# A change to a kernel

A Trainium2 kernel in raw Bass. Each change is traced through the code before it is run; then its result is given, and at the end why.

## The inputs

From the reference program:

~~~python
kernel_name = 'mk_sandwich_d2_jaxref_r8_a6b464'
~~~

The reference program's inputs, by name, type and shape:

~~~text
L0_attn_x: float32 [8, 256, 256]
L0_attn_Wq: float32 [256, 256]
L0_attn_Wk: float32 [256, 256]
L0_attn_Wv: float32 [256, 256]
L0_attn_Wo: float32 [256, 256]
L0_ffn_Wr: float32 [64, 256]
L0_ffn_router_bias: float32 [64]
L0_ffn_affinity: float32 [64, 4]
L0_ffn_te_W1: float32 [128, 256]
L0_ffn_te_b1: float32 [128]
L0_ffn_te_W2: float32 [4, 128]
L0_ffn_te_b2: float32 [4]
L0_ffn_Wg: float32 [64, 256, 64]
L0_ffn_Wu: float32 [64, 256, 64]
L0_ffn_Wd: float32 [64, 64, 256]
L0_ffn_Sg: float32 [2, 256, 256]
L0_ffn_Su: float32 [2, 256, 256]
L0_ffn_Sd: float32 [2, 256, 256]
L1_attn_Wq: float32 [128, 256]
L1_attn_Wk: float32 [128, 256]
L1_attn_Wv: float32 [256, 256]
L1_attn_Wog: float32 [256, 256]
L1_attn_Wig: float32 [8, 256]
L1_attn_big: float32 [8]
L1_attn_Wfg: float32 [8, 256]
L1_attn_bfg: float32 [8]
L1_attn_gamma: float32 [8, 32]
L1_attn_Wout: float32 [256, 256]
L1_ffn_w_gate: float32 [256, 1024]
L1_ffn_w_up: float32 [256, 1024]
L1_ffn_w_down: float32 [1024, 256]
~~~

## The kernel

This version passes the check below. Parts that the changes do not touch are left out, as marked.

~~~python
from contextlib import ExitStack
import numpy as np
import concourse.bass as bass
from concourse import mybir
ALU = mybir.AluOpType
ACT = mybir.ActivationFunctionType
AXX = mybir.AxisListType.X
F32 = mybir.dt.float32
F32R = mybir.dt.float32r
BF16 = mybir.dt.bfloat16
F16 = mybir.dt.float16
U32 = mybir.dt.uint32
P = 128
NB, T, D = 8, 256, 256
# ... lines 15 to 19 left out
H0, HD0 = 16, 16
# ... lines 21 to 44 left out
def build(nc, io, out):
    ctx = ExitStack()
    with ctx:
# ... lines 48 to 51 left out
        SS = ctx.enter_context(nc.psum_tensor("S", [P, 2048], F32))
        S = [SS[:, i * 512:(i + 1) * 512] for i in range(4)]
# ... lines 54 to 70 left out
        best0 = sb("best0", [P, H0, 3])
        onesr = sb("onesr", [P, 2, 2 * HD0])
# ... lines 73 to 86 left out
            def view(shape, dt=F32):
                n = int(np.prod(shape[1:]))
                words = n if dt in (F32, U32) else (n + 1) // 2
                v = arena[0:shape[0], at[0]:at[0] + words]
                at[0] += words
                assert at[0] * 4 <= nbytes, (name, at[0] * 4)
                if dt != F32:
                    v = v.bitcast(dt)
                if len(shape) == 3:
                    v = v.rearrange("p (a b) -> p a b", b=shape[2])
                if len(shape) == 4:
                    v = v.rearrange("p (a b c) -> p a b c", b=shape[2], c=shape[3])
                return v
# ... lines 100 to 102 left out
        view, rewind = views("attn_w", 29 * 1024)
        wq0 = view([P, KC, H0 * HD0])
        wk0 = view([P, KC, H0 * HD0])
# ... lines 106 to 111 left out
        rewind()
        comb = view([P, NT, E])
        rank = view([P, NT, E])
        rmask = view([P, NT, E])
        maskb = view([P, E, NT], BF16)
        maskt = rmask.rearrange("p i e -> p (i e)")[:, 0:NT * E // 2].bitcast(BF16).rearrange("p (i e) -> p i e", e=E)
        top = view([P, NT, 8])
        rZ = view([P, NT])
        rS = view([P, NT])
        rewind()
        values16 = view([P, E, NT], F16)
        view([P, NT, E])
        marks, mark = (view([P, E, NT], F16) for _ in range(2))
        rewind()
        ab = view([P, 4, 512])
        c1 = view([P, 1, 512], BF16)
        c2 = view([P, 2, 512], BF16)
        c3 = view([P, 3, 512], BF16)
        tallies = [view([P, 512], BF16) for _ in range(2)]
        rewind()
        view([P, NT, D])
        wr = view([P, KC, E])
        wq1 = view([P, KC, 256])
        wk1 = view([P, KC, 256])
        wv1 = view([P, KC, D])
        wog1 = view([P, KC, D])
        wo1 = view([P, KC, D])
        gam = view([P, KC])
        wgates = view([P, KC, 32 + H1])
        big = view([H1, 1])
        bfg = view([H1, 1])
        big15 = view([H1, 1])
        bfg15 = view([H1, 1])
        raw = sb("raw", [P, RING, BW])
        parts = sb("parts", [P, NI * 2 * BW + 4096], F32R)
        wpart = parts[:, 0:NSH * 2 * BW].rearrange("p (a k w) -> p a k w", a=NSH, k=2)
        hp = parts[:, NSH * 2 * BW:NSH * 2 * BW + 4096].rearrange("p (m k t) -> p m k t", m=4, k=2)
        sel1 = parts[:, NI * 2 * BW + 2048:NI * 2 * BW + 3072].rearrange("p (h t) -> p h t", h=H1)
        gA = parts[:, NI * 2 * BW + 3072:NI * 2 * BW + 3072 + T]
        words = [0]
        def in_parts(n):
            words[0] += 2 * KC * n
            return parts[:, words[0] - 2 * KC * n:words[0]].rearrange("p (k c w) -> p k c w", k=2, c=KC)
        wq_p, wk_p, wv_p, wo_p, xn_p, z_p = (in_parts(n) for n in (512, 512, D, D, T, T))
        qk_at = parts[:, NI * 2 * BW - 4096:]
        qm0, kh0, kl0 = (parts[:, 8192 + i * 2048:10240 + i * 2048].rearrange("p (b g t) -> p b g t", b=2, g=4)
                         for i in range(3))
        qh0, nmh, nm0, selc = (parts[:, 14336 + i * T:14592 + i * T] for i in range(4))
        q1, k1 = (qk_at[:, 4096 + i * 1024:4096 + (i + 1) * 1024].rearrange("p (k g t) -> p k g t", k=2, g=2)
                  for i in range(2))
        lastw = parts[:, 0:NI * 2 * BW].rearrange("p (n k w) -> p n k w", n=NI, k=2)
        hsp = parts[:, NI * 2 * BW:].rearrange("p (k j t) -> p k j t", k=2, j=4)
        te1 = sb("te1", [P, KC, P])
        te_b1 = sb("te_b1", [P, 1])
        te2 = sb("te2", [P, ND])
        te_b2 = sb("te_b2", [NB, ND])
        aff = sb("aff", [ND, E])
        rbias = sb("rbias", [P, E])
        lg_all = sb("lg_all", [P, NT, E])
        xmT = sb("xmT", [P, KC, NB])
        view, rewind = views("work", 42 * 1024)
        xn = view([P, 2, D])
        xnT = view([P, KC, T])
        tmp = view([P, 2, D])
        vpad = [view([P, 2, H0, 2 * HD0]) for _ in range(2)]
        pt = [view([P, 2, 384]) for _ in range(6)]
        nmx = view([P, 2, P])
        rinv = view([P, T])
        zf = view([P, T])
        xn2T = view([P, KC, T])
        rewind()
        sgl = [view([P, 512]) for _ in range(2)]
        hf = [view([P, 512]) for _ in range(2)]
        rsel = view([P, NT, E])
        tdx = view([ND, NB, P])
        dom = view([P, NB, E])
        topi = view([P, NT, 8], U32)
        rmx = view([P, NT])
        row = view([P, NT, TOPK])
        row_sum = view([P, NT, TOPK])
        row_hi = view([P, NT, TOPK], F16)
        row_lo = view([P, NT, TOPK], F16)
        at_lo, at_hi = ([view([P, 4, XB * TOPK], F16).rearrange("p i (x k) -> p i x k", k=TOPK) for _ in range(2)]
                        for _ in range(2))
        nblk = view([P, E])
        upto = view([P, E])
        slot0 = view([P, E])
        past = view([P, E])
        ebcol = view([P, 1])
        shst = [view([P, 512]) for _ in range(2)]
        lg = lg_all[:]
        rewind()
        more_weights = view([P, 4, 512]).rearrange("p a b -> p (a b)")
        more_weights = [more_weights[:, 0:BW], more_weights[:, BW:2 * BW],
                        lg_all[:].rearrange("p i e -> p (i e)")[:, 0:BW]]
        xg = view([P, RING, 2 * D]).rearrange("p n (b d) -> p n b d", b=2)
        xT = view([P, 2, 2 * D]).rearrange("p n (b c t) -> p n b c t", b=2, c=KC)
        yflat = view([P, RING, 2 * D])
        ysb = yflat.rearrange("p n (b h d) -> p n b h d", b=2, h=2)
        gat1 = yflat.rearrange("p (t n) (k d) -> p t (n k) d", t=2, d=D)
        sgx = view([P, 2, 2 * P])
        hx = view([P, 2, 2 * P])
        sum1, tmp0 = sgx, hx
        rewind()
        view([P, 4, 512])
        tmp2 = view([P, 2, D])
        hb = view([P, 8, 512])
        rewind()
        view([P, 2, D])
        view([P, KC, T])
        view([P, 2, D])
        v1 = view([P, 2, H1, DV1 + 1])
        eo = view([P, 2, D])
        gi = view([H1, T])
        gf = view([H1, T])
        gls = view([H1, T])
        gF = view([H1, T])
        gm = view([H1, T])
        gAf = view([H1, T])
        gG = view([H1, T])
        ones1 = view([H1, T])
        gcol = view([P, 2, H1])
        em = view([P, 2, H1])
        dec = [view([P, 384]) for _ in range(2)]
        wt = [view([P, 384]) for _ in range(4)]
        den = view([P, 2, H1])
        hn = view([P, 2, D])
        hc = view([P, 2, D])
        sq = hn
# ... lines 241 to 258 left out
        names = """x_in x_more w_qk w_a w_te w_raw0 w_raw1 w_raw2 w_raw3 w_ffn w_c pool_c const_done
            ln_mv ln_rs
            a_xn a_xt a_xtc a_qk a_q a_k a_vps a_v a_sc a_mx a_nmx a_nmt a_nmh a_nm a_st a_exp a_cut a_pv a_zn a_ztc a_y
            a_wh a_wl a_xtl a_ztl a_yr a_xn2 a_x2t a_x2c a_xall a_xlo a_xm a_lg a_lgc
# ... lines 263 to 278 left out
        ln_at = {what: 3 * NB + i for i, what in enumerate(ln_order)}
# ... lines 280 to 290 left out
        def head_pairs(w):
            return w.rearrange("p c (n r e) -> p (c n) r e", r=2, e=HD0)
        def head_rows(w):
            return w.rearrange("p c (n e) -> p (c n) e", e=HD0)
        def twice(w):
            return head_rows(w).unsqueeze(2).to_broadcast([P, KC * H0, 2, HD0])
# ... lines 297 to 303 left out
        def _(sp):
# ... lines 305 to 354 left out
            for half in range(2):
                sp.wait_ge(s["e_dn"], XPAIR)
                if half:
                    sp.wait_ge(s["f_wl"], NSH + RING)
                sp.dma_start(raw[:], io["ffn"][half * RING:(half + 1) * RING].rearrange("n p w -> p n w")
# ... lines 360 to 371 left out
        def _(pool):
# ... lines 373 to 377 left out
            def causal(b, u):
                p = pt[(8 * b + u) % 6]
                pool.wait_ge(s["a_exp"], 8 * b + u + 1)
                for half in range(2):
                    diagonal = p[:, :, 2 * half * P:(2 * half + 1) * P]
# ... lines 383 to 399 left out
            for v in vpad:
# ... lines 401 to 407 left out
            pool.memset(onesr[:], 0.0)
# ... lines 409 to 413 left out
            for k in range(2):
                pool.memset(onesr[:, k, k * HD0:(k + 1) * HD0], 1.0)
# ... lines 416 to 517 left out
                    denominators(0, cp)
                    head_event(0, cp)
                    gathers(3)
                    continue
                ln_event(ln_at["out", b - 1], cp)
                if more:
                    gather_rows(b + 3, (2, 3))
                ln_event(ln_at["res", b - 1], cp)
                if more:
                    gather_rows(b + 3, (4,))
                if b + 2 < NB:
                    ln_event(ln_at["moe", b + 2], cp)
                denominators(b, cp)
                head_event(b, cp)
                if more:
                    gather_rows(b + 3, (5, 6, 7))
                    shared_row(b + 3)
            base += 4 * NB
            for i in range(STEPS + 4):
                u, n = divmod(i, NI)
                if i == 5:
                    ln_event(ln_at["out", NB - 1], cp)
                if i == 6:
                    ln_event(ln_at["res", NB - 1], cp)
                if i < STEPS and u and n in (5, 6):
                    ln_event(base + 2 * (u - 1) + n - 5, cp)
            ln_event(base + 2 * (NUNIT - 1), cp, 4)
        @block.scalar
        def _(act):
            def input_copy(b):
                act.wait_ge(s["a_xt"], b + 1)
                act.activation(xn_p[:, 0], halves(O), ACT.Copy).then_inc(s["a_xtc"], 1)
            def query_copies(b, g):
                act.wait_ge(s["a_qk"], 4 * b + g + 1)
                act.activation(qh0, O[:, 0:T], ACT.Copy)
                act.activation(kh0[:, b % 2, g, :], O[:, T:2 * T], ACT.Copy).then_inc(s["a_q"], 1)
            def maxima_copy(b):
                act.wait_ge(s["a_nmt"], b + 1)
                act.activation(nmh, Z[:, 0:T], ACT.Copy).then_inc(s["a_nmh"], 1)
            def exponentials(b, u):
                n = 8 * b + u
                act.wait_ge(s["a_st"], n + 1)
                if n >= 6:
                    act.wait_ge(s["a_pv"], (n - 6) // 4 + 1)
                at = 512 * turned_banks(b, u)
                act.activation(pt[n % 6], SS[:, at:at + 1024].rearrange("p (r x) -> p r x", r=2)[:, :, 0:384], ACT.Exp
                               ).then_inc(s["a_exp"], 1)
            def output_copy(b, c):
                act.wait_ge(s["a_zn"], 2 * b + c + 1)
                act.activation(z_p[:, 0, c, :], zf, ACT.Copy).then_inc(s["a_ztc"], 1)
            def next_input_copies(b):
                act.wait_ge(s["a_x2t"], b + 1)
                if b:
                    act.wait_ge(s["a_xm"], b)
                act.activation(xn2T, halves(O), ACT.Copy).then_inc(s["a_x2c"], 1)
                act.activation(xr[:, 0, :, b * T:(b + 1) * T], halves(O), ACT.Copy).then_inc(s["a_xall"], 1)
            def attention(i):
                now, nxt, prev = 0 <= i < NB, 0 <= i + 1 < NB, 0 <= i - 1 < NB
                if now:
                    maxima_copy(i)
                if nxt:
                    query_copies(i + 1, 1)
# ... lines 580 to 590 stand in the diff
                    if 0 <= i + 2 < NB and u == 6:
                        query_copies(i + 2, 0)
                    if now and u == 7:
                        output_copy(i, 0)
            act.wait_ge(s["w_qk"], 32)
            for w, wp, scale in ((wq0, wq_p, 0.25), (wk0, wk_p, 1.0)):
                act.activation(head_pairs(wp[:, 0]), twice(w), ACT.Copy, scale=scale).then_inc(s["a_wh"], 1)
            def high_weights(j):
                act.wait_ge(s[f"w_raw{j}"], 16)
                act.activation(wpart[:, j, 0, :], raw[:, j, :], ACT.Copy).then_inc(s["f_wh"], 1)
            for i in range(-2, NB + 2):
                attention(i)
                if i == -2:
                    act.wait_ge(s["w_a"], 48)
                    for w, wp in ((wv0, wv_p), (wo0, wo_p)):
                        act.activation(wp[:, 0], w, ACT.Copy).then_inc(s["a_wh"], 1)
                if i == NB - 1:
                    act.wait_ge(s["a_vps"], NB)
                    for j in range(NSH - 1):
                        high_weights(j)
            act.wait_ge(s["t_mm"], 1)
            act.wait_ge(s["w_te"], 96)
            act.activation(h1T[:], S[3][:, 0:NB], ACT.Gelu, bias=te_b1[:, 0:1], scale=1.0 / T).then_inc(s["t_act"], 1)
            high_weights(NSH - 1)
            def hidden_unit(n):
                act.wait_ge(s["f_g"], n + 1)
                if n >= 2:
                    act.wait_ge(s["f_h"], n - 1)
                act.activation(sgl[n % 2], S[n % 2][:], ACT.Silu).then_inc(s["f_sg"], 1)
                if n == 0:
                    act.wait_ge(s["t_vec"], 1)
                    act.activation(td[:], tl[:], ACT.Exp).then_inc(s["t_act"], 1)
                act.wait_ge(s["f_h"], n + 1)
                act.activation(hp[:, n % 4, 0, :], hf[n % 2], ACT.Copy).then_inc(s["f_hh"], 1)
            def shared_rows(q):
                act.wait_ge(s["f_blk"], q + 1)
                for k in (2 * q, 2 * q + 1):
                    if k >= 2:
                        act.wait_ge(s[f"sh_o{k % 2}"], 16 * (k // 2))
                    act.activation(shst[k % 2], (T0, T1, Z, O)[k % 4], ACT.Copy).then_inc(s["f_rows"], 1)
            def masks_by_tile():
                act.wait_ge(s["r_mask"], 1)
                act.activation(maskt, maskb.rearrange("p e i -> p i e"), ACT.Copy).then_inc(s["r_mask"], 1)
            def token_marks(c):
                act.wait_ge(s["r_hot"], 2 * c + 1)
                for i in range(4):
                    last = act.activation(at_hi[c % 2][:, i].rearrange("p x k -> p (x k)"),
                                          at_hi[c % 2][:, i].rearrange("p x k -> p (x k)"), ACT.Copy,
                                          scale=rowid[:, 4 * c + i, 0:1])
                last.then_inc(s["r_oh"], 1)
            for n in range(AHEAD):
                hidden_unit(n)
                if n == 5:
                    masks_by_tile()
                if n in (6, 10):
                    shared_rows((n - 6) // 4)
                if n == 10:
                    token_marks(0)
            for c in range(1, 4):
                token_marks(c)
            shared_rows(2)
            def expert_inputs(i):
# ... lines 653 to 761 left out
                if i % 4 == 0 and i:
                    act.wait_ge(s["d_cmp"], i // 4)
                act.activation(ab[:, i % 4, :], hb[:, i % 8, :], ACT.Abs).then_inc(s["d_abs"], 1)
            def high_hidden(i):
                act.wait_ge(s["d_hs"], i + 1)
                if i >= 4:
                    act.wait_ge(s["d_dn"], i - 3)
                act.activation(hsp[:, 0, i % 4, :], hb[:, i % 8, :], ACT.Copy).then_inc(s["d_hh"], 1)
            silu(0)
            for i in range(STEPS + 3):
                if i < STEPS:
                    magnitudes(i)
                if i >= 3 and i % 4 != 3:
                    high_hidden(i - 3)
                if i == 2:
                    head_rows_copy(NB)
                if i + 1 < STEPS:
                    silu(i + 1)
                if i == 9:
                    final_input_copy(NB - 1)
                if i >= 3 and i % 4 == 3:
                    high_hidden(i - 3)
            act.wait_ge(s["ln_rs"], LAST_LN)
            for t in range(2):
                last = act.activation(hb[:, 0, t * D:(t + 1) * D], LAST_ROWS[1][:, t * D:(t + 1) * D], ACT.Copy,
                                      scale=rstd[:, 2 + t:3 + t])
            last.then_inc(s["d_y"], 1)
        @block.tensor
        def _(pe):
            def transposes(src, bank):
                for t in range(2):
                    for c in range(KC):
                        last = pe.transpose(bank[:, c * T + t * P:c * T + (t + 1) * P], src[:, t, c * P:(c + 1) * P],
                                            ident[:])
                return last
            def project(dst, lhs, rhs, t):
                for c in range(KC):
                    last = pe.matmul(dst, lhs[:, c, t * P:(t + 1) * P], rhs[:, c, :], start=(c == 0), stop=(c == KC - 1))
                return last
            for n in ("a_xall", "c_xall"):
                pe.sem_inc(s[n], 1)
            def input_transposes(b):
                pe.wait_ge(s["a_xn"], b + 1)
                if b:
                    pe.wait_ge(s["a_q"], 4 * b)
                    pe.wait_ge(s["a_k"], 4 * b)
                transposes(xn, O).then_inc(s["a_xt"], 1)
            def three(dst, a, b, start, stop):
                pe.matmul(dst, a(0), b(0), start=start, stop=False, skip_group_check=True)
                pe.matmul(dst, a(0), b(1), start=False, stop=False, skip_group_check=True)
                return pe.matmul(dst, a(1), b(0), start=False, stop=stop, skip_group_check=True)
            def project_parts(dst, lhs, rhs, t):
                for c in range(KC):
                    last = three(dst, lambda k: lhs[:, k, c, t * P:(t + 1) * P], lambda k: rhs[:, k, c, :],
                                 c == 0, c == KC - 1)
                return last
            M = (SS[:, 0:1024], TT)
            def project_qk(b, g):
                if g == 0:
                    pe.wait_ge(s["a_xtl"], b + 1)
                else:
                    pe.wait_ge(s["a_q"], 4 * b + g)
# ... lines 824 to 829 stand in the diff
                    for c in range(KC):
                        last = three(O[:, o:o + T], lambda k: w[:, k, c, g * P:(g + 1) * P],
                                     lambda k: xn_p[:, k, c, :], c == 0, c == KC - 1)
                last.then_inc(s["a_qk"], 1)
            def project_v(b):
                pe.wait_ge(s["a_q"], 4 * b + 2)
# ... lines 836 to 843 stand in the diff
            def cover(dst, mask, n):
                pe.matmul(dst, identb[:], bc(mask[:].unsqueeze(1), [P, n, P]), start=True, stop=False,
                          skip_group_check=True)
            def diagonals(bank, mask):
                cover(bank[:, 0:512].rearrange("p (h t) -> p h t", t=T)[:, :, 0:P], mask, 2)
            def scores(nb, b, u):
                if nb is not None:
                    pe.wait_ge(s["a_k"], 4 * nb + (u ^ 1) // 2 + 1)
                    if 8 * nb + u >= 2:
                        pe.wait_ge(s["a_mx"], 8 * nb + u - 1)
                if nb is not None:
                    for r in range(2):
                        diagonals(M[u % 2][:, r * 512:(r + 1) * 512], mask_ts)
                def plain(r, late):
                    g, j = (u ^ 1) // 2, 2 * ((u ^ 1) % 2) + r
                    rows = slice(32 * j, 32 * j + 32)
                    bank = M[u % 2][:, r * 512:(r + 1) * 512]
                    dst, to, fro = (bank[:, P:3 * P], slice(P, T), slice(0, T))
                    if not late:
                        dst, to, fro = bank[:, 0:P], slice(0, P), slice(0, P)
                    return pe.matmul(dst, qm0[rows, nb % 2, g, to], kh0[rows, nb % 2, g, fro], start=False, stop=True,
                                     skip_group_check=True)
                def turned(r, half, k):
                    g, j = u // 2, 2 * (u % 2) + r
                    rows = slice(32 * j, 32 * j + 32)
                    side = (kh0, kl0)[k][rows, b % 2, g, half * P:(half + 1) * P] if k < 2 else                         bc(selc[rows, 2 * u + r:2 * u + r + 1], [32, P])
                    top = (qm0[rows, b % 2, g, :] if k < 2 else nm0[rows, :])[:, half * P:T]
                    bank = S[turned_banks(b, u) + r]
                    return pe.matmul(bank[:, 2 * half * P:(2 + half) * P], side, top,
                                     start=k == 0 and half == 0, stop=k == 2,
                                     skip_group_check=True)
                for late in (True, False):
                    if nb is not None:
                        for r in range(2):
                            last = plain(r, late)
                if nb is not None:
                    last.then_inc(s["a_sc"], 1)
                if b is not None:
                    if u == 0:
                        pe.wait_ge(s["a_nm"], b + 1)
                    pe.wait_ge(s["a_exp"], 8 * b + u - (b == NB - 1 and u > 0))
                    if b == NB - 1 and u == 1:
                        pe.wait_ge(s["a_mx"], 8 * NB)
                    for k in range(3):
                        for half in range(2):
                            for r in range(2):
                                last = turned(r, half, k)
                    last.then_inc(s["a_st"], 1)
            def maxima_rows(b):
                pe.wait_ge(s["a_nmx"], b + 1)
                if b:
                    pe.wait_ge(s["a_zn"], 2 * b - 1)
                for t in range(2):
                    last = pe.transpose(Z[:, t * P:(t + 1) * P], nmx[:, t, :], ident[:])
                last.then_inc(s["a_nmt"], 1)
            def values(b, c):
                pe.wait_ge(s["a_cut"], 8 * b + 4 * c + 4)
                pe.wait_ge(s["a_v"], b + 1)
                if c and b + 1 < NB:
                    pe.wait_ge(s["a_nm"], b + 2)
                elif c:
                    pe.wait_ge(s["a_zn"], 2 * b + 1)
                elif b:
                    pe.wait_ge(s["a_yr"], b)
                for r in range(2):
                    for half in range(2):
                        for what in range(2):
                            for u in range(4):
                                p = pt[(8 * b + 4 * c + u) % 6][:, r, (2 * half) * P:(2 + half) * P]
                                side = onesr[:, r, :] if what else vpad[b % 2][:, half, 8 * c + 2 * u + r, :]
                                last = pe.matmul(Z[32 * u:32 * u + 32, what * T + half * P:(what + 1) * T], side, p,
                                                 start=(r == 0 and half == 0 and what == 0), stop=True,
                                                 skip_group_check=True)
                last.then_inc(s["a_pv"], 1)
            def project_out(b):
                pe.wait_ge(s["a_ztl"], 2 * b + 2)
                if b == 0:
                    pe.wait_ge(s["a_wl"], 4)
                for t in range(2):
                    last = project_parts(Z[:, t * D:(t + 1) * D], z_p, wo_p, t)
# ... lines 924 to 929 stand in the diff
                    pe.wait_ge(s["a_k"], last_group)
                else:
                    pe.wait_ge(s["a_lgc"], b)
                transposes(xn_all[:, 2 * b:2 * b + 2, :], O).then_inc(s["a_x2t"], 1)
            def router_logits(b):
                pe.wait_ge(s["a_xall"], b + 2)
                if b == 0:
                    pe.wait_ge(s["w_a"], 48)
                if b + 3 < NB:
                    pe.wait_ge(s["a_q"], 4 * (b + 3) + 3)
                    pe.wait_ge(s["a_k"], 4 * (b + 3) + 3)
                for t in range(2):
                    last = project(O[:, t * E:(t + 1) * E], xn2T, wr, t)
                last.then_inc(s["a_lg"], 1)
            def attention(i):
                now, nxt, prev = 0 <= i < NB, 0 <= i + 1 < NB, 0 <= i - 1 < NB
                if now:
                    maxima_rows(i)
# ... lines 948 to 961 stand in the diff
                        router_logits(i - 2)
                    if 0 <= i + 2 < NB and u == 5:
                        input_transposes(i + 2)
                    if now and u == 5:
                        values(i, 0)
                    if 0 <= i + 2 < NB and u == 6:
                        project_qk(i + 2, 0)
                if 0 <= i + 2 < NB:
                    project_qk(i + 2, 1)
            input_transposes(0)
            pe.wait_ge(s["a_wl"], 2)
            project_qk(0, 0)
            project_qk(0, 1)
            pe.wait_ge(s["const_done"], 1)
            for i in range(-1, NB + 2):
                attention(i)
            pe.wait_ge(s["a_exp"], 8 * NB)
            pe.wait_ge(s["a_mx"], 8 * NB)
            pe.wait_ge(s["a_lgc"], NB)
            pe.wait_ge(s["a_xm"], NB)
            pe.wait_ge(s["w_te"], 96)
            for c in range(KC):
                last = pe.matmul(S[3][:, 0:NB], te1[:, c, :], xmT[:, c, :], start=(c == 0), stop=(c == KC - 1))
            last.then_inc(s["t_mm"], 1)
            def task_logits():
                pe.wait_ge(s["t_act"], 1)
                pe.matmul(S[3][0:NB, 0:ND], h1T[:], te2[:], start=True, stop=True).then_inc(s["t_mm"], 1)
            def task_rows():
                pe.wait_ge(s["t_vec"], 2)
                pe.transpose(S[3][0:ND, 0:NB], td[:], ident[0:NB, 0:NB]).then_inc(s["t_mm"], 1)
            def domains():
                pe.wait_ge(s["t_vec"], 3)
                for i in range(NB):
                    last = pe.matmul(S[3][:, i * E:(i + 1) * E], tdx[:, i, :], aff[:], start=True, stop=True)
                last.then_inc(s["t_mm"], 1)
            def expert_counts():
                pe.wait_ge(s["r_mask"], 2)
                for i in range(NT):
                    last = pe.matmul(S[3][:, 0:E], onesb[:], maskt[:, i, :], start=(i == 0), stop=(i == NT - 1))
                last.then_inc(s["r_tot"], 1)
            def ranks(k):
                pe.wait_ge(s["r_used"], k + 1)
                ranks_of = S[3][:].rearrange("p (i e) -> p i e", e=E)
                for j in range(8 * k + 8):
                    n = min(8, 8 * k + 7 - j)
                    if j >= 8 * k:
                        last = pe.matmul(ranks_of[:, j - 8 * k, :], cumb[:], maskt[:, j, :], start=(j == 0), stop=(n == 0),
                                         skip_group_check=True)
                    if n:
                        pe.matmul(ranks_of[:, 8 - n:8, :], onesb[:], bc(maskt[:, j:j + 1, :], [P, n, E]),
                                  start=(k == 1 and j == 0), stop=False, skip_group_check=True)
                last.then_inc(s["r_tot"], 1)
            def block_table():
                pe.wait_ge(s["r_ebc"], 1)
                pe.wait_ge(s["r_used"], 3)
                pe.transpose(S[3][0:1, 0:XB], ebcol, ident[:]).then_inc(s["r_ebT"], 1)
            def block_rows(c):
                pe.wait_ge(s["r_oh"], c + 1)
                pe.wait_ge(s["r_hot"], 2 * c + 2)
                if c == 0:
                    pe.wait_ge(s["r_eb"], 1)
# ... lines 1023 to 1027 left out
            pe.wait_ge(s["a_xall"], NB + 1)
# ... lines 1029 to 1110 left out
            def expert_down(i):
# ... lines 1112 to 1114 left out
                for b in range(2):
                    for half in range(2):
                        r0, o = 64 * half, b * EW + 2 * P
                        last = pe.matmul(Y[i % 2][:, half * 512 + b * P:half * 512 + (b + 1) * P],
# ... lines 1119 to 1264 left out
                if i == 0:
                    pe.wait_ge(s["c_hv"], NB)
                if i == NI:
                    pe.wait_ge(s["c_xall"], NB + 1)
                if n == 0 and u >= 2:
                    pe.wait_ge(s["d_x"], u - 1)
                rows_down((u + 1) % 2, lambda k: hsp[:, k, n % 4, :], lambda k: lastw[:, n, k, 2 * KC * P:BW],
                          n == 0, n == NI - 1).then_inc(s["d_dn"], 1)
            for i in range(STEPS + 5):
                if 2 <= i < STEPS:
                    hidden(i)
                if i == 2:
                    head_rows(NB)
                if i == 4:
                    output_rows(NB)
                if i == 9:
                    final_input_transposes(NB - 1)
                if i >= 5:
                    down2(i - 5)
        @block.vector
        def _(dve):
            def ln_stats(srcs, event, ch):
                ln_moments(srcs, ch)
                dve.wait_ge(s["ln_rs"], event + 1)
            def ln_moments(srcs, ch):
                for t, src in enumerate(srcs):
                    last = dve.bn_stats(st[:, t, :], src)
                ch(last)
                for t in range(2):
                    last = dve.bn_aggr(mv[:, t, :], st[:, t, :])
                last.then_inc(s["ln_mv"], 1)
            def ln_apply(dsts, srcs):
                for t, (dst, src) in enumerate(zip(dsts, srcs)):
                    last = dve.tensor_scalar(dst, src, mv[:, t, 0:1], rstd[:, t:t + 1], ALU.subtract, ALU.mult)
                return last
            def tile(i):
                return x_sb[:, bass.ds(i, 1), :].squeeze(1)
            ch = Chain(dve, s["cha"])
            ln_count = [0]
            def moments(srcs):
                ln_count[0] += 1
                ln_moments(srcs, ch)
            def moments_ready():
                dve.wait_ge(s["ln_rs"], ln_count[0])
            def input_stats(b):
                if b == 1:
                    dve.wait_ge(s["x_more"], 16)
                moments([tile(2 * b + t) for t in range(2)])
            def input_norm(b):
                moments_ready()
                if b:
                    dve.wait_ge(s["a_xt"], b)
                ln_apply([xn[:, t, :] for t in range(2)], [tile(2 * b + t) for t in range(2)]).then_inc(s["a_xn"], 1)
            def input_low(b):
                dve.wait_ge(s["a_xtc"], b + 1)
                dve.tensor_tensor(xn_p[:, 1], halves(O), xn_p[:, 0], ALU.subtract).then_inc(s["a_xtl"], 1)
            def key_copies(b, g):
                dve.wait_ge(s["a_q"], 4 * b + g + 1)
                dve.scalar_tensor_tensor(qm0[:, b % 2, g, :], qh0, negm[:, 0:1], O[:, 0:T], ALU.mult, ALU.add)
                dve.tensor_tensor(kl0[:, b % 2, g, :], O[:, T:2 * T], kh0[:, b % 2, g, :], ALU.subtract
                                  ).then_inc(s["a_k"], 1)
            def value_copy(b):
                dve.wait_ge(s["a_vps"], b + 1)
                for k in range(2):
                    last = dve.tensor_copy(
                        vpad[b % 2][:, :, k::2, k * HD0:(k + 1) * HD0].rearrange("p t h e -> p (t h) e"),
                        O[:].rearrange("p (t h r e) -> p (t h) r e", t=2, r=2, e=HD0)[:, :, k, :])
                last.then_inc(s["a_v"], 1)
            def maxima(b, u):
                h = 2 * (u ^ 1)
                pair = (SS[:, 0:1024], TT[:])[u % 2].rearrange("p (r x) -> p r x", r=2)
                dve.wait_ge(s["a_sc"], 8 * b + u + 1)
                dve.tensor_reduce(best0[:, h:h + 2, :], pair[:, :, 0:3 * P].rearrange("p r (k x) -> p r k x", x=P), AXX,
                                  ALU.max, negate=True).then_inc(s["a_mx"], 1)
            def spread_maxima(b):
                dve.wait_ge(s["a_mx"], 8 * b + 8)
                ch(dve.tensor_tensor(best0[:, :, 1], best0[:, :, 1], best0[:, :, 2], ALU.min))
                dve.tensor_copy(nmx.rearrange("p t (n h) -> p t n h", h=H0),
                                bc(best0[:, :, 0:2].rearrange("p h t -> p t h").unsqueeze(2), [P, 2, P // H0, H0])
                                ).then_inc(s["a_nmx"], 1)
            def maxima_low(b):
                dve.wait_ge(s["a_nmh"], b + 1)
                dve.scalar_tensor_tensor(nm0, nmh, negm[:, 0:1], Z[:, 0:T], ALU.mult, ALU.add).then_inc(s["a_nm"], 1)
            def normalise(b, c):
                dve.wait_ge(s["a_pv"], 2 * b + c + 1)
                ch(dve.reciprocal(rinv, Z[:, T:2 * T]))
                dve.tensor_tensor(zf, rinv, Z[:, 0:T], ALU.mult).then_inc(s["a_zn"], 1)
            def output_low(b, c):
                dve.wait_ge(s["a_ztc"], 2 * b + c + 1)
                dve.tensor_tensor(z_p[:, 1, c, :], zf, z_p[:, 0, c, :], ALU.subtract).then_inc(s["a_ztl"], 1)
            def output_stats(b):
                dve.wait_ge(s["a_y"], b + 1)
                moments([Z[:, t * D:(t + 1) * D] for t in range(2)])
            def output_norm(b):
                moments_ready()
                ch(ln_apply([tmp[:, t, :] for t in range(2)], [Z[:, t * D:(t + 1) * D] for t in range(2)]))
                dve.sem_inc(s["a_yr"], 1)
            def residual(b):
                both = x_sb[:, 2 * b:2 * b + 2, :]
                ch(dve.tensor_tensor(both, both, tmp, ALU.add))
                moments([tile(2 * b + t) for t in range(2)])
            def next_input_norm(b):
                moments_ready()
                ln_apply([xn_all[:, 2 * b + t, :] for t in range(2)], [tile(2 * b + t) for t in range(2)]
                         ).then_inc(s["a_xn2"], 1)
            def next_input_low(b):
                dve.wait_ge(s["a_x2c"], b + 1)
                dve.tensor_reduce(xmT[:, :, b:b + 1], xn2T, AXX, ALU.add).then_inc(s["a_xm"], 1)
                dve.wait_ge(s["a_xall"], b + 2)
                dve.tensor_tensor(xr[:, 1, :, b * T:(b + 1) * T], xn2T, xr[:, 0, :, b * T:(b + 1) * T],
                                  ALU.subtract).then_inc(s["a_xlo"], 1)
            def router_copy(b):
                dve.wait_ge(s["a_lg"], b + 1)
                dve.tensor_copy(lg_all[:, 2 * b:2 * b + 2, :],
                                O[:, 0:2 * E].rearrange("p (t e) -> p t e", e=E)).then_inc(s["a_lgc"], 1)
            def attention(i):
                now, nxt, prev = 0 <= i < NB, 0 <= i + 1 < NB, 0 <= i - 1 < NB
                if now:
                    maxima_low(i)
                if nxt:
                    key_copies(i + 1, 1)
                for u in range(8):
                    if nxt:
# ... lines 1388 to 1401 stand in the diff
                        router_copy(i - 2)
                    if prev and u == 4:
                        output_norm(i - 1)
                    if nxt and u == 4:
                        key_copies(i + 1, 3)
                    if prev and u == 4:
                        residual(i - 1)
                    if prev and u == 5:
                        next_input_norm(i - 1)
                    if 0 <= i + 2 < NB and u == 5:
                        input_low(i + 2)
                    if now and u == 5:
                        normalise(i, 0)
                    if 0 <= i - 2 < NB and u == 2:
                        next_input_low(i - 2)
                    if 0 <= i + 2 < NB and u == 6:
                        key_copies(i + 2, 0)
                    if 0 <= i + 3 < NB and u == 6:
                        input_stats(i + 3)
                if nxt:
                    spread_maxima(i + 1)
                if now:
                    output_low(i, 0)
            dve.wait_ge(s["pool_c"], 2)
            ch(dve.tensor_reduce(negm[:], ident[:].rearrange("p (j r h) -> p j r h", r=2, h=HD0)[:, :, 1, :],
                                 mybir.AxisListType.XY, ALU.add))
            ch(dve.tensor_scalar(negm[:], negm[:], -1.0, None, ALU.mult))
            ch(dve.tensor_reduce(rinv[:, 0:H0], ident[:].rearrange("p (n h) -> p h n", h=H0), AXX, ALU.add))
            ch(dve.tensor_copy(selc[:, 0:H0], rinv[:, 0:H0]))
            dve.wait_ge(s["x_in"], 16)
            input_stats(0)
            input_norm(0)
            dve.wait_ge(s["w_qk"], 32)
            for i, (w, wp, scale) in enumerate(((wq0, wq_p, 0.25), (wk0, wk_p, 1.0))):
                dve.wait_ge(s["a_wh"], i + 1)
                for r in range(2):
                    last = dve.scalar_tensor_tensor(head_pairs(wp[:, 1])[:, :, r, :], head_rows(w), scale,
                                                    head_pairs(wp[:, 0])[:, :, r, :], ALU.mult, ALU.subtract)
                last.then_inc(s["a_wl"], 1)
            for i in range(-2, NB + 2):
                attention(i)
                if i == -2:
                    dve.wait_ge(s["w_a"], 48)
                    for k, (w, wp) in enumerate(((wv0, wv_p), (wo0, wo_p))):
                        dve.wait_ge(s["a_wh"], k + 3)
                        dve.tensor_tensor(wp[:, 1], w, wp[:, 0], ALU.subtract).then_inc(s["a_wl"], 1)
                    dve.wait_ge(s["const_done"], 1)
            assert ln_count[0] == 3 * NB
            chr_ = ch
            def task_softmax():
                dve.wait_ge(s["w_te"], 96)
                dve.wait_ge(s["t_mm"], 2)
                chr_(dve.tensor_tensor(tl[:], S[3][0:NB, 0:ND], te_b2[:], ALU.add))
                chr_(dve.tensor_reduce(tm[:], tl[:], AXX, ALU.max, negate=True))
                dve.tensor_scalar(tl[:], tl[:], tm[:, 0:1], None, ALU.add).then_inc(s["t_vec"], 1)
            def task_weights():
                dve.wait_ge(s["t_act"], 2)
                chr_(dve.tensor_reduce(tm[:], td[:], AXX, ALU.add))
                chr_(dve.reciprocal(tm[:], tm[:]))
                dve.tensor_scalar(td[:], td[:], tm[:, 0:1], None, ALU.mult).then_inc(s["t_vec"], 1)
            def task_copies():
                dve.wait_ge(s["t_mm"], 3)
# ... lines 1464 to 1642 left out
            for i in range(XPAIR + 1):
                if i < XPAIR:
# ... lines 1645 to 1647 left out
                    for half in range(2):
                        last = dve.tensor_tensor(hx[64 * half:64 * half + 64, i % 2, :], sgx[64:128, i % 2, :],
# ... lines 1650 to 1952 left out
~~~

## The check

Each version is built for the chip and then run in the instruction-level simulator with its race detector on. The run must end, and the outputs must be finite and agree with the reference within bounds. A version can fail by a data race, a semaphore race, a deadlock, NaN or inf, wrong values, a read of memory that it has not written, or a refusal by the build. The simulator fills memory that was never written with NaN and refuses most reads of bytes that still belong to an earlier tile.

## Change 1, to the kernel above

~~~diff
--- before.py
+++ after.py
@@ -580,11 +580,11 @@
                 for u in range(8):
                     if now:
                         exponentials(i, u)
-                    if 0 <= i - 2 < NB and u == 0:
+                    if 0 <= i - 2 < NB and u == 1:
                         next_input_copies(i - 2)
                     if nxt and u in (2, 4):
                         query_copies(i + 1, u // 2 + 1)
-                    if prev and u == 1:
+                    if prev and u == 2:
                         output_copy(i - 1, 1)
                     if 0 <= i + 2 < NB and u == 5:
                         input_copy(i + 2)
@@ -824,6 +824,8 @@
                     pe.wait_ge(s["a_k"], 4 * b + g)
                 if g == 2:
                     pe.wait_ge(s["a_v"], b + 1)
+                    if b >= 3:
+                        pe.wait_ge(s["a_xall"], b - 1)
                 if g == 3 and b >= 3:
                     pe.wait_ge(s["a_lgc"], b - 2)
                 for w, o in ((wq_p, 0), (wk_p, T)):
@@ -836,8 +838,6 @@
                 pe.wait_ge(s["a_k"], 4 * b + 2)
                 if b == 0:
                     pe.wait_ge(s["a_wl"], 3)
-                if b >= 3:
-                    pe.wait_ge(s["a_xall"], b - 1)
                 for t in range(2):
                     last = project_parts(O[:, t * D:(t + 1) * D], xn_p, wv_p, t)
                 last.then_inc(s["a_vps"], 1)
@@ -924,6 +924,8 @@
                 last.then_inc(s["a_y"], 1)
             def next_input_transposes(b):
                 pe.wait_ge(s["a_xn2"], b + 1)
+                if b + 3 < NB:
+                    pe.wait_ge(s["a_v"], b + 4)
                 if b + 2 < NB:
                     last_group = 4 * (b + 3) + 2 if b + 3 < NB else 4 * NB
                     pe.wait_ge(s["a_q"], last_group)
@@ -948,14 +950,14 @@
                 for u in range(8):
                     if nxt or now:
                         scores(i + 1 if nxt else None, i if now else None, u)
-                    if 0 <= i - 2 < NB and u == 0:
+                    if nxt and u == 0:
+                        project_v(i + 1)
+                    if 0 <= i - 2 < NB and u == 1:
                         next_input_transposes(i - 2)
-                    if prev and u == 0:
+                    if prev and u == 1:
                         values(i - 1, 1)
                     if nxt and u in (2, 4):
                         project_qk(i + 1, u // 2 + 1)
-                    if nxt and u == 1:
-                        project_v(i + 1)
                     if prev and u == 3:
                         project_out(i - 1)
                     if 0 <= i - 2 < NB and u == 3:
@@ -1388,14 +1390,14 @@
                         maxima(i + 1, u)
                     if 1 <= i + 2 < NB and u == 0:
                         input_norm(i + 2)
-                    if prev and u == 0:
+                    if nxt and u == 0:
+                        value_copy(i + 1)
+                    if prev and u == 1:
                         normalise(i - 1, 1)
                     if nxt and u == 2:
                         key_copies(i + 1, 2)
-                    if prev and u == 1:
+                    if prev and u == 2:
                         output_low(i - 1, 1)
-                    if nxt and u == 1:
-                        value_copy(i + 1)
                     if prev and u == 3:
                         output_stats(i - 1)
                     if 0 <= i - 2 < NB and u == 3:
~~~

### Trace

1. The diff, hunk by hunk.
 - ACT attention: `next_input_copies(i - 2)` moves from u=0 to u=1 and `output_copy(i - 1, 1)` from u=1 to u=2. Touches O, xn2T, xr, zf, z_p; a_x2t, a_x2c, a_xall, a_zn, a_ztc.
 - PE `project_qk`: at g=2 a wait a_xall >= b-1 is added for b>=3. Bank O.
 - PE `project_v`: the same wait is removed. Bank O, a_vps.
 - PE `next_input_transposes`: adds a_v >= b+4 when b+3 < NB. Bank O.
 - PE attention: `project_v(i + 1)` moves from u=1 to u=0, the transposes and `values(i - 1, 1)` from u=0 to u=1. Touches O, Z, vpad, pt.
 - DVE attention: `value_copy(i + 1)` moves from u=1 to u=0, `normalise(i - 1, 1)` from u=0 to u=1, `output_low(i - 1, 1)` from u=1 to u=2. Touches vpad, O, Z, rinv, zf, z_p.

2. Bank O in a middle trip, i=3. Its order, from the end of trip 2 through u=4, is now project_qk(4,1), project_v(4), transposes(1), project_qk(4,2), router_logits(1), project_qk(4,3).
 - project_v(4) waits `a_q` and `a_k` >= 18, so both readers of group 1 are done.
 - transposes(1) wait a_v >= 5. That is value_copy(4), the reader of project_v(4).
 - project_qk(4,2) waits a_xall >= 3. The semaphore starts at 1 through `pe.sem_inc`, so 3 means next_input_copies(1) is done, its O reads included.
 - Is b>=3 the right bound? transposes(i-2) exist from i=2, where b=i+1=3. It matches.
 - project_qk(4,3) waits a_lgc >= 2, the copy of router_logits(1).
 Bank O closes on `pe.wait_ge(s["a_xall"], b - 1)` in its new place.

3. Bank O in the last trips. At i=7, transposes(5) take last_group=32 on a_q and a_k, and no a_v wait because 5+3 is not below 8. value_copy(7) was already required by project_qk(7,2) through `a_v` >= 8. For b=6 and 7, `a_lgc` >= b covers the router copy. No hole is found here.

4. Does the pt ring of 6 stall? exponentials(i,2) has n-6 = 8(i-1)+4, so it waits a_pv >= 2(i-1)+2, which values(i-1,1) supplies. PE issues that at u=1, after scores u=1, whose wait is a_exp >= 8i+1 (8i at i=7). Scores at u=2 need a_exp >= 8i+2 at most, which exponentials(i,1) supplies; that one needs only a_pv >= 2(i-1)+1, from values(i-1,0). No cycle.

5. Does the new a_v wait on PE close a cycle? At i=2, transposes(0) wait a_v >= 4, that is value_copy(3). DVE reaches it after maxima_low(2), key_copies(3,1), maxima(3,0) and input_norm(4).
 - maxima(3,0) needs a_sc 25, which scores u=0 gives before this point.
 - maxima_low(2) needs maxima_copy(2), from maxima_rows(2).
 - value_copy(3) needs a_vps 4, from project_v(3) at u=0.
 - input_norm(4) needs a_xt 4, from the trip before, and ln_rs; the DVE order of `moments` calls is unaltered. The Pool lines that serve ln_rs in attention are left out.
 PE passes the wait as far as the printed lines show.

6. Z, zf and z_p. values(i-1,1) still waits a_nm >= i+1, so maxima_low(i) has read Z. normalise(i-1,1) at u=1 is followed by output_copy and output_low at u=2. In DVE's u=2, `key_copies(i+1,2)` precedes output_low; ACT also does query_copies(i+1,2) before output_copy, so both advance. project_out at u=3 waits a_ztl >= 2(i-1)+2. normalise(i,0) at u=5 rewrites zf after that. Closed by the `a_ztc` and `a_ztl` waits.

7. xn2T: the copy of block b waits a_x2t >= b+1. Those transposes waited a_xn2 >= b+1, which DVE raises at u=5 of trip b+1, after next_input_low(b-1) at u=2 of that trip. router_logits(b-1) precedes the transposes on PE, and the Trainium skill's TensorE page says matmuls complete in program order. Closed.

8. vpad has two buffers. The writer is `vpad[b % 2][:, :, k::2, ...]` in value_copy(b). The reader is `side = ... vpad[b % 2][:, half, 8 * c + 2 * u + r, :]` in values(b, c). In trip i, value_copy(i+1) writes vpad[(i+1)%2] and values(i-1,1) reads vpad[(i-1)%2], the same buffer. What holds the write behind the read?
 - value_copy(b) has one wait: `dve.wait_ge(s["a_vps"], b + 1)`, satisfied by project_v(b).
 - Before the change PE issued values(i-1,1) at u=0 and project_v(i+1) at u=1. In-order matmul completion made a_vps imply that the read was done.
 - Now project_v(i+1) is at u=0 and values(i-1,1) at u=1. a_vps no longer implies the read.

9. First trips by hand.
 - i=-1: value_copy(0) fills vpad[0]. i=0: value_copy(1) fills vpad[1]; no values(-1,1) exists, so there is no clash.
 - i=1: project_v(2) raises a_vps to 3. DVE runs maxima_low(1), key_copies(2,1), maxima(2,0), input_norm(3), value_copy(2), which writes vpad[0]. PE runs scores u=1, then values(0,1), which reads vpad[0] for heads 8 to 15. No transposes(-1) exist, so the new a_v wait is absent.

10. Is there any order between those two at i=1?
 - Write before read: scores u=1 waits a_k >= 9, a_mx >= 16 (block 1's maxima) and a_exp >= 9. values(0,1) waits a_cut >= 8, a_v >= 1 and a_nm >= 2. a_v >= 1 is only value_copy(0), and a_nm >= 2 is maxima_low(1), earlier on DVE than value_copy(2). None includes value_copy(2).
 - Read before write: the write needs only a_vps >= 3 and earlier DVE work, whose waits name PE work up to scores u=0 and project_v(2). values(0,1) comes later, and its a_pv is first waited on DVE by normalise(0,1) at u=1, after the write.
 The accesses overlap in vpad[0] and nothing orders them. This is a data race.

11. Later trips. From i=2 to i=6 transposes(i-2) precede values(i-1,1) on PE and wait a_v >= i+2, so value_copy(i+1) has surely replaced the buffer. values(1,1) then multiplies block 1's probabilities by block 3's values: finite but wrong. At i=7 there is no project_v(8), so values(6,1) is sound.

12. Ranking. The vpad race at i=1 comes first and follows from the wait lists, whatever the timing. The ordered overwrite from i=2 on would give wrong values, but later and seen only at comparison. No deadlock, semaphore fault or build refusal follows from the printed lines. The forecast is a data race between DVE's value_copy(2) and PE's values(0,1) on vpad[0].

Verdict before the run: it fails with a data race (chance of passing: 3 in 100).

### Result

The version failed with a data race.

~~~text
RaceCondition: Single-core race (core 0)
WRITE(work) without proper synchronization with prior op READ(work) which is PE instruction #433, but this WRITE is only synchronized with PE instructions through #414.
Prior Instruction I-5342 :  PE Matmult wait:S[a_nm]>=2 out=[dt.float32@ZO_set:[[1024, 32], [1, 256]]] in=[dt.float32@work_set+6656:[[10752, 128], [1, 256]], dt.float32@work_set+1792:[[10752, 128], [1, 32]]] start_tensor_calc=True stop_tensor_calc=True tile_size=(128, 32) tile_position=(0, 0) 
Current Instruction I-10918 : DVE TensorCopy wait:S[a_vps]>=3 out=[dt.float32@work_set+1536:[[10752, 128], [64, 16], [1, 16]]] in=[dt.float32@ZO_set+512:[[1024, 128], [32, 16], [1, 16]]] 
~~~

## Trying a fix

Steps 8 to 10 found it: I-10918 is value_copy(2) with a_vps>=3, I-5342 is values(0,1) with a_nm>=2. The copy must wait for a_pv 2b-2; by step 11's wait, `values(i - 1, 1)` must then precede the transposes, or PE and DVE deadlock.

~~~diff
--- before.py
+++ after.py
@@ -953,8 +953,8 @@
                     if nxt and u == 0:
                         project_v(i + 1)
+                    if prev and u == 1:
+                        values(i - 1, 1)
                     if 0 <= i - 2 < NB and u == 1:
                         next_input_transposes(i - 2)
-                    if prev and u == 1:
-                        values(i - 1, 1)
                     if nxt and u in (2, 4):
                         project_qk(i + 1, u // 2 + 1)
@@ -1328,4 +1328,6 @@
             def value_copy(b):
                 dve.wait_ge(s["a_vps"], b + 1)
+                if b >= 2:
+                    dve.wait_ge(s["a_pv"], 2 * b - 2)
                 for k in range(2):
                     last = dve.tensor_copy(
~~~

With b=i+1 the new count is 2i, reached exactly by values(i-1,1), so the buffer is rewritten only after its read. The new risk is a cycle: values(i-1,1) needs scores u=1, exponentials(i,0), maxima_low(i) and the cuts of block i-1, none of which needs value_copy(i+1) by the printed lines. The left-out Pool order is a small remaining risk, since normalise(i-1,1) formerly waited for the same read in DVE's u=0. Chance of passing: 88 in 100.

The patched version passed the check.

The run bears out the wait and the swap together; neither was run alone, and the patched version was not run on a chip. The patch cures the fault: the count 2b-2 is exactly the read's own. `project_v(i + 1)` stays ahead of `values(i - 1, 1)` on PE. The overlap that the wait removes was the race at i=1; from i=2 to i=6 the copy already came wholly before the read, so there was none. With the same swap, placing the copy after `normalise(i - 1, 1)` on DVE would also do by the printed waits (not run).

## Why change 1 failed

The rule: a wait on a semaphore covers only its producer and the work ordered before that producer. It comes from the code and the message. Before the change `project_v(i + 1)` stood behind `values(i - 1, 1)` on PE, so its increment of `a_vps` covered the read. On DVE `normalise(i - 1, 1)`, which waits for `a_pv` 2i, also stood before `value_copy(i + 1)`; the change put it behind the copy, so both orders were lost.

A chip would be harmed. From i=2 to i=6 the `a_v` wait in `next_input_transposes` puts the overwrite before the read, by the code (not run).

The trace in hindsight. Steps 8 to 10 decided it. The second fault, step 11's ordered overwrite from i=2 to i=6, is absent from the patched version because the read now precedes both the copy and the transposes that wait for it. Step 5 left the Pool lines for `ln_rs` open. The patched version ends in the simulator with the added `a_pv` wait, so neither the `a_v` wait nor those lines cause a deadlock there, and the bank O moves of steps 2 and 3 raise no race in that run.

To carry over. When a producer such as `project_v` is moved ahead of a reader on the same queue, check every ring buffer whose rewrite was held behind that reader through the producer's semaphore, and see whether another wait still holds it, such as one earlier on the writer's queue. If none does, give the rewrite a wait on the reader's own count or place it behind such a wait, and check that nothing in front of the reader waits for the rewrite.
